# A change to a kernel

A Trainium2 kernel in raw Bass. Each change is traced through the code before it is run; then its result is given, and at the end why.

## The inputs

From the reference program:

~~~python
kernel_name = 'mk_conv_preact_d2_conv_nchw512_8e5964'
~~~

The reference program's inputs, by name, type and shape:

~~~text
x: float32 [2, 512, 64, 64]
L0_conv_dw_w: float32 [512, 1, 3, 3]
L0_conv_dw_b: float32 [512]
L0_conv_ln_g: float32 [512]
L0_conv_ln_b: float32 [512]
L0_conv_off_w: float32 [512, 288]
L0_conv_off_b: float32 [288]
L0_conv_mask_w: float32 [512, 144]
L0_conv_mask_b: float32 [144]
L0_conv_in_w: float32 [512, 512]
L0_conv_in_b: float32 [512]
L0_conv_out_w: float32 [512, 512]
L0_conv_out_b: float32 [512]
L1_conv_w_main: float32 [256, 512, 3, 3]
L1_conv_w_1x1: float32 [256, 512, 1, 1]
L1_conv_w31: float32 [256, 512, 1, 1]
L1_conv_bn31: float32 [4, 256]
L1_conv_w33: float32 [256, 256, 3, 3]
L1_conv_bn33: float32 [4, 256]
L1_conv_wa1: float32 [256, 512, 1, 1]
L1_conv_bna1: float32 [4, 256]
L1_conv_bna2: float32 [4, 256]
L1_conv_fuse_weight: float32 [4]
L1_conv_c_score: float32 [1024]
~~~

## The kernel

This version passes the check below. Parts that the changes do not touch are left out, as marked.

~~~python
from contextlib import ExitStack
import concourse.bass as bass
from concourse import mybir
ALU = mybir.AluOpType
ACT = mybir.ActivationFunctionType
AX_X = mybir.AxisListType.X
F32 = mybir.dt.float32
I32 = mybir.dt.int32
IMAGES, C, SIDE = 2, 512, 64
PIXELS = SIDE * SIDE
P = 128
CT = C // P
ROWS = 8
PX = ROWS * SIDE
CHUNKS = SIDE // ROWS
PAD = SIDE + 2
MAP = PAD * PAD
GROUPS, POINTS, GC = 16, 9, 32
GP = GROUPS * POINTS
OM = 3 * GP
TILES = PX // P
KG = TILES * GROUPS
REACH = 2.0
NEAR = 5
WIN = 8
CELL = WIN * WIN * GROUPS
BEFORE = 3
# ... lines 28 to 42 stand in the diff
TAPS = 9
DW_PE = 2
# ... lines 45 to 58 left out
TILE_A, TILE_B, TILE_O, SLOT_TILES = 0, 1, 2, 4
SPILLS = (1, 2)
PLANES, QROWS = 6, 4
# ... lines 62 to 65 left out
W_A, W_B = 0, 3 * PLANES * CT * P
W_O = W_B + 3 * PLANES * MT * P
W_COLS = W_O + CT * MID
UNITS_A = 3
UNITS = 6
# ... lines 71 to 75 left out
JOBS = [None] * 32
# ... lines 77 to 84 left out
class Chain:
    def __init__(self, eng, sem):
        self.eng, self.sem, self.base, self.n = eng, sem, 0, 0
# ... lines 88 to 90 left out
    def wait(self, back=0):
        self.eng.wait_ge(self.sem, self.base + self.n - back)
    def enter(self, i, per):
        self.start, self.per = self.base + self.n, per
# ... lines 95 to 98 left out
def conv_preact_program(nc, x, chan, in_w, in_b, wom, bom, out_w, w31, wmain_o, w33_o, w1_o, wa_o,
                        bn, fuse, score, score_col, consts, out):
    with ExitStack() as ctx:
        def sb(name, shape, dt=F32):
            return ctx.enter_context(nc.sbuf_tensor(name, shape, dt))
        def sem(name):
# ... lines 105 to 111 stand in the diff
        samp_d = dram("samp_d", [C, PIXELS])
        mid_d = [dram(f"mid_d{n}", [C * CHUNKS, PX]) for n in range(IMAGES)]
        w_d = dram("w_d", [P, W_COLS])
        w31s_d = dram("w31s_d", [P, MT * C])
        edge_d = dram("edge_d", [PAD, PAD])
# ... lines 117 to 125 left out
        rowidx = sb("rowidx", [P, SLOT_TILES + 1, IMAGES, CHUNKS], I32)
        jobidx = sb("jobidx", [P, 4, IMAGES], I32)
# ... lines 128 to 143 left out
        def views(*shapes):
            at, made = 0, []
# ... lines 146 to 162 left out
        ps = ctx.enter_context(nc.psum_tensor("ps", [P, 8, 512], F32))
# ... lines 164 to 168 left out
        zero_ready, zero_out, border_ready = sem("zero_ready"), sem("zero_out"), sem("border_ready")
# ... lines 170 to 183 left out
        fill_out, row_zero, w_zero = sem("fill_out"), sem("row_zero"), sem("w_zero")
        cell_zero, diag_ready, rstd_ps = sem("cell_zero"), sem("diag_ready"), sem("rstd_ps")
        dwd_ready, dw_ps, dw_sb = sem("dwd_ready"), sem("dw_ps"), sem("dw_sb")
        cell_out, cell_last, row_ready = sem("cell_out"), sem("cell_last"), sem("row_ready")
# ... lines 188 to 194 stand in the diff
        o_ps, x1_ready, x1_copied, x1_counted = sem("o_ps"), sem("x1_ready"), sem("x1_copied"), sem("x1_counted")
        x1_out = [sem("x1_out0"), sem("x1_out1")]
        l1o_in, l1a_in, l1b_in, tzero = sem("l1o_in"), sem("l1a_in"), sem("l1b_in"), sem("tzero")
        g_ps, g_free, v_ready, job_added = (sem(s) for s in ("g_ps", "g_free", "v_ready", "job_added"))
        res_in = [sem(f"res_in{k}") for k in range(4)]
# ... lines 200 to 207 stand in the diff
        far_step = [sem(f"far_step{n}") for n in range(IMAGES)]
        far_w = [sem(f"far_w{n}") for n in range(IMAGES)]
# ... lines 210 to 215 left out
        FAR_STEPS = CHUNKS * TILES * GROUPS
# ... lines 217 to 219 left out
        (wmain_sb, w33_sb, w1_sb, wa_sb, w31_raw, w31s, oh_a, oh_b, oh_o, sel33, bi9, sc_row, cmp_a, cmp_b, zeros,
         wstage, long_iota, prep) = views(
            [MT, TAPS * C], [MT, TAPS * MID], [MT, C], [MT, C], [CT, MID], [MT, C], [3, MT, P], [MT, P], [2, MT, MID],
            [TAPS, MT * P], [MT, TAPS * TAPS], [2 * C], [2 * C], [2 * C], [2 * C], [PLANES + 3, CT * P], [2 * C], [200])
        (in_w_sb, hc, wom_sb, bom_sb, in_b_sb, y, ge, xp, om, tents, cell_acc, prod, diag, dwd, cell_row) = views(
# ... lines 225 to 232 stand in the diff
            [W_B], [PLANES, QPX], [PLANES, CT * PLANE], [2, CT * PLANE], [4, QPX], [300], [CT, MID], [MT, PAD, PAD], [4, PX], [ROWS, PAD], [PX])
        u_b, lw = u_a[:, W_B // 2:], u_a[:, 0:TAPS * CT * P]
        u_o = msb.rearrange("p a f -> p (a f)")[:, 0:CT * MID]
        (clear_of_u, s_iota, s_w1, s_w31s, s_sel33, s_bi9, s_oh, s_main, s_33, s_slot, vb, edge, s_out) = views(
            [W_B], [P], [MT, C], [MT, C], [MT * P], [MT, TAPS * TAPS], [3, MT, P], [MT, C], [MT, MID], [3 * MT], [P], [PIXELS], [4, PX])
        assert 128 + 4 * C + MT * P + MT * 81 + 6 * P + 2 * C + MT * MID + 6 + P + PIXELS + 4 * PX <= PLANES * QPX + 8 * CT * PLANE + 4 * QPX + 300
# ... lines 239 to 246 left out
        fw = prep[:, 88:92]
        counts = prep[:, 92:96]
# ... lines 249 to 255 stand in the diff
        def held(eng, semaphore, value):
            eng.wait_ge(semaphore, value)
            eng.sem_inc(passed, 1)
        def barrier(eng, k):
            eng.drain().then_inc(phase_done, 1)
            eng.wait_ge(phase_done, 5 * k)
        def x1_rows(n, c):
# ... lines 263 to 285 stand in the diff
        block = ctx.enter_context(nc.Block())
        @block.sync
        def _(sp):
# ... lines 289 to 305 left out
            sp.dma_start(w33_sb, w33_o.rearrange("(o p) c -> p o c", p=P)).then_inc(small_w_in, 16)
            sp.dma_start(wmain_sb, wmain_o.rearrange("(o p) c -> p o c", p=P)).then_inc(main_w_in, 16)
# ... lines 308 to 314 stand in the diff
            sp.dma_start(w31s_d, w31s.rearrange("p o c -> p (o c)")).then_inc(side_out, 16)
            for u in range(UNITS):
                sp.wait_ge(wu_done, u + 1)
                tiles = CT if u < UNITS_A else MT
                at = u * PLANES * CT * P if u < UNITS_A else W_B + (u - UNITS_A) * PLANES * MT * P
                sp.dma_start(w_d[:, at:at + PLANES * tiles * P].rearrange("p (a f) -> p a f", a=PLANES),
                             wstage[:, 0:PLANES, 0:tiles * P]).then_inc(wp_out, 16)
            sp.wait_ge(wp_sb, GROUPS_W)
# ... lines 323 to 329 stand in the diff
                sp.dma_start(in_w_sb, in_w.rearrange("(t p) o -> p t o", p=P)).then_inc(l0w_in, 16)
# ... lines 331 to 333 left out
                def fill(c):
                    if n == 0:
                        for part in range(FILLS):
                            dst = bass.AP(tensor=cell_d.tensor, offset=c * (CHUNK_PAIRS * W_PAIR) + part * (P * 2 * C),
                                          ap=[[2 * C, P], [1, 2 * C]])
                            sp.dma_start(dst, zero_d).then_inc(fill_out, 16)
                fill(0)
# ... lines 341 to 361 stand in the diff
                    store_projection(c + 1, c + (n * CHUNKS + 1))
# ... lines 363 to 365 left out
                    store_cells(sp, c, c + n * CHUNKS, cell_out, 0)
                if n == 0:
                    sp.wait_ge(fill_out, CHUNKS * 16 * FILLS)
# ... lines 369 to 388 stand in the diff
                with sp.Fori(1, PAIRS // 8 - 1) as i:
# ... lines 390 to 396 stand in the diff
                with sp.If(flag > 0):
                    with sp.Fori(0, CHUNKS) as c:
                        sp.wait_ge(far_sb[n], led(c * KG))
                        sp.dma_start(f_om.rearrange("p a q f -> p (a q f)"), om_d[bass.ds(c, 1)].rearrange("a p f -> p (a f)")).then_inc(far_load[n], 16)
                        with sp.Fori(0, TILES) as k:
# ... lines 402 to 410 stand in the diff
                                sp.dma_start(dst, f_out[0:GC, :].rearrange("p (r x) -> p r x", r=2)).then_inc(far_out[n], 16)
                                held(sp, far_out[n], led(it * 16 + 16))
                    sp.wait_ge(far_out[n], led(16 * CHUNKS * TILES * GROUPS))
                    with sp.Fori(0, CHUNKS) as c:
                        held(sp, redo_out[n], led(after_far(16, c * 16)))
                        held(sp, redo_copied[n], after_far(8, c))
                        held(sp, redo_counted[n], after_far(1, c))
                        sp.dma_start(s_buf[:, 0], samp_d[:, bass.ds(c * PX, PX)].rearrange("(t p) f -> p t f", p=P)).then_inc(redo_in[n], 16)
                        sp.dma_start(x1_buf[:, 0], x[n, :, bass.ds(c * PX, PX)].rearrange("(t p) f -> p t f", p=P)).then_inc(redo_in[n], 16)
# ... lines 420 to 434 left out
        def _(pool):
            chain = Chain(pool, pool_step)
            pool.memset(zeros, 0.0).then_inc(zero_ready, 1)
            pool.wait_ge(zero_ready, 1)
            pool.dma_start(zero_d, zeros).then_inc(cell_last, 16)
# ... lines 440 to 448 left out
            for n in range(IMAGES):
# ... lines 450 to 455 left out
                pool.memset(cell_row, 0.0).then_inc(row_zero, 1)
                def clear_cells(c):
                    inverse_root(var[:, :], TILES, c + (POW_IMAGE * n + 3))
                    held(pool, row_ready, led(c * TILES + n * (CHUNKS * TILES)))
                    pool.memset(cell_acc, 0.0).then_inc(cell_zero, 1)
                clear_cells(0)
                with pool.Fori(1, CHUNKS) as c:
                    clear_cells(c)
                    if n == 0:
                        held(pool, fill_out, c * (16 * FILLS))
# ... lines 466 to 474 stand in the diff
                barrier(pool, ph(n, PH_FAR))
# ... lines 476 to 481 left out
                def gather(bm, cc, slot):
                    chain.did(pool.tensor_copy(jobidx[:, slot, :], rowidx[:, bm, :, bass.ds(cc, 1)].rearrange("p n a -> p (n a)")))
                    held(pool, pool_step, chain.base + chain.n)
                    pool.indirect_dma_start(
                        out=rbuf[:, slot, :], out_offset=None, in_=mid_d[n],
                        in_offset=bass.IndirectOffsetOnAxis(ap=jobidx[:, slot, 0:1], axis=0),
                        bounds_check=C * CHUNKS - 1, oob_is_err=False).then_inc(res_in[slot], 16)
                def scatter(slot, job):
                    held(pool, job_added, job + 5)
                    pool.indirect_dma_start(
                        out=out, out_offset=bass.IndirectOffsetOnAxis(ap=jobidx[:, slot, n:n + 1], axis=0),
                        in_=rbuf[:, slot, :], in_offset=None,
                        bounds_check=IMAGES * C * CHUNKS - 1, oob_is_err=False).then_inc(res_out[slot], 16)
                def four_jobs(quad):
                    for k in range(4):
                        if n * QUADS + quad:
                            held(pool, res_out[k], (n * QUADS + quad) * 16)
                        tile, chunk = JOBS[quad * 4 + k]
# ... lines 500 to 502 left out
                    scatter(2, (n * QUADS + quad) * 4 + 2)
                    scatter(3, (n * QUADS + quad) * 4 + 3)
                def spill(sk, quads):
# ... lines 506 to 509 left out
                    with pool.If(flag > 0):
# ... lines 511 to 518 stand in the diff
                                    in_offset=bass.IndirectOffsetOnAxis(ap=jobidx[:, k, 0:1], axis=0),
                                    bounds_check=C * CHUNKS - 1, oob_is_err=False).then_inc(s_.rows_in, 16)
                            held(pool, s_.dve, i * 4 + (S_DVE + 4))
                            for k in range(4):
                                pool.indirect_dma_start(
                                    out=out, out_offset=bass.IndirectOffsetOnAxis(ap=jobidx[:, k, n:n + 1], axis=0),
                                    in_=rbuf[:, k, :], in_offset=None,
                                    bounds_check=IMAGES * C * CHUNKS - 1, oob_is_err=False).then_inc(s_.rows_out, 16)
# ... lines 527 to 538 left out
        def _(act):
            chain = Chain(act, act_step)
            act.drain().then_inc(xp_sb, 2)
            for semaphore in (row_ready, *x1_out):
                act.sem_inc(semaphore, 1)
            act.drain().then_inc(s_free, 4)
            act.drain().then_inc(g_free, 4)
            act.drain().then_inc(x1_copied, 2)
# ... lines 547 to 558 left out
            for q in range(SEL_GROUPS):
                act.wait_ge(side_ps, MT + q + 1)
                taps = min(2, TAPS - 2 * q)
                act.activation(sel33[:, 2 * q:2 * q + taps, :], ps[:, 4 + q % 2, 0:taps * MT * P].rearrange("p (a f) -> p a f", a=taps),
                               ACT.Copy).then_inc(side_sb, 1)
            for g in range(GROUPS_W):
# ... lines 565 to 568 left out
                src = ps[:, g % 4, 0:CT * P if u < UNITS_A or u >= UNITS else MT * P]
# ... lines 570 to 587 left out
            for n in range(IMAGES):
                if n:
                    normalise(2 * n + 1)
                def head(c, cg):
# ... lines 592 to 605 left out
                    act.activation(diag, ps[:, 2, 0:PX], ACT.Square).then_inc(musq_done, 1)
                    for k in range(TILES):
                        act.wait_ge(xp_ps, led(TILES * cg + k + 1))
                        act.wait_ge(xp_out[k % 2], led(cg * (16 * TILES // 2) + 16 * (k // 2)))
                        act.activation(xp[:, k % 2, :], ps[:, k % 2, :], ACT.Copy).then_inc(xp_sb, 1)
                    act.wait_ge(ln_done, led(cg + 1))
                    for t in range(CT):
                        act.activation(y[:, t, :].rearrange("p (k r x) -> p k r x", k=TILES, r=2),
                                       by_tile(ge[:, t, :].rearrange("p (y x) -> p y x", y=ROWS)), ACT.Gelu, bias=chan_sb[:, t, 11:12], scale=chan_sb[:, t, 10:11]).then_inc(gelu_done, 1)
                def cells(c, cg, last):
# ... lines 616 to 626 left out
                    if not last:
                        head(c + 1, cg + 1)
                    act.wait_ge(cell_ready, led(cg + 1))
                    act.wait_ge(cell_out, led(cg * CELLS_OUT - n * CELLS_OUT))
# ... lines 631 to 645 stand in the diff
                    chain.enter(c, NEAR)
                    cells(c, c + n * CHUNKS, False)
# ... lines 648 to 650 left out
                def load_x_chunk(c, par, i):
                    held(act, x1_out[par], led((n * (CHUNKS // 2) + i) * 16))
                    held(act, x1_counted, c + (n * CHUNKS + 1))
                    act.dma_start(x1_buf[:, par], x[n, :, bass.ds(c * PX, PX)].rearrange("(t p) f -> p t f", p=P)).then_inc(x1_in[par], 16)
                def keep_x1(c, par):
                    act.wait_ge(x1_ready, c + (n * CHUNKS + 3))
                    for t in range(CT):
                        ins = act.activation(H4[:, t, bass.ds(c * ROWS + 1, ROWS), 1:SIDE + 1],
                                             x1_buf[:, par, t, :].rearrange("p (y x) -> p y x", y=ROWS), ACT.Copy)
# ... lines 660 to 682 stand in the diff
                collect(CHUNKS - 2, 0, CHUNKS // 2 - 1, False)
                collect(CHUNKS - 1, 1, CHUNKS // 2 - 1, False, CHUNK_PAIRS - 2)
                keep_x1(CHUNKS - 1, 1)
                for par in range(2):
                    act.wait_ge(x1_out[par], led(16 * (n + 1) * CHUNKS // 2))
# ... lines 688 to 713 left out
                def evict(tile, bias, first, q, jobs):
                    for pair in range(3):
                        act.wait_ge(g_ps, gbase + first + 3 * q + pair + 1)
                        if pair == 0:
                            act.wait_ge(job_added, jbase + jobs + 4)
                        src = ps[:, (3 * q + pair) % 4, :]
# ... lines 720 to 727 left out
                def spill(sk, jobs):
# ... lines 729 to 731 left out
                    with act.If(flag > 0):
                        act.dma_start(s_w31s.rearrange("p o c -> p (o c)"), w31s_d).then_inc(s_.raw_in, 16)
                        act.dma_start(s_w1, w1_o.rearrange("(o p) c -> p o c", p=P)).then_inc(s_.raw_in, 16)
                        act.dma_start(s_iota, consts[:, K_LONG:K_LONG + P]).then_inc(s_.raw_in, 16)
                        for ky in range(3):
                            src = bass.AP(tensor=edge_d.tensor, offset=ky * PAD, ap=[[1, 3], [PAD, SIDE], [1, SIDE]])
                            act.dma_start(edge[3 * ky:3 * ky + 3, :].rearrange("p (y x) -> p y x", y=SIDE), src).then_inc(s_.raw_in, 16)
                        for tap in range(TAPS):
                            held(act, s_.pe, 1 + 2 * tap) if tap else held(act, s_.raw_in, 96)
                            act.dma_start(s_main, wmain_o.rearrange("(o p) c -> p o c", p=P)[:, :, tap * C:(tap + 1) * C]).then_inc(s_.raw_in, 16)
                            act.dma_start(s_33, w33_o.rearrange("(o p) c -> p o c", p=P)[:, :, tap * MID:(tap + 1) * MID]).then_inc(s_.raw_in, 16)
                            act.wait_ge(s_.pe, 1 + 2 * tap + 1)
                            act.activation(s_sel33, ps[:, 4, 0:MT * P], ACT.Copy).then_inc(s_.act, 1)
                            act.wait_ge(s_.pe, 1 + 2 * tap + 2)
                            act.activation(lw[:, tap * CT * P:(tap + 1) * CT * P], ps[:, 5, :], ACT.Copy).then_inc(s_.act, 1)
                        act.activation(vb[0:TAPS, :], ps[0:TAPS, 7, 0:P], ACT.Copy).then_inc(s_.act, 1)
                        with act.Fori(0, CHUNKS // 4) as i:
                            for k in range(4):
                                act.wait_ge(s_.pe, i * 4 + (S_PE + k + 1))
                                act.wait_ge(s_.dve, i * 4 + S_DVE)
                                act.activation(s_out[:, k, :], ps[:, k, :], ACT.Identity, bias=prm[:, SLOT_TILES, V_BIAS:V_BIAS + 1],
                                               scale=prm[:, SLOT_TILES, V_SCALE:V_SCALE + 1]).then_inc(s_.act, 1)
# ... lines 754 to 764 left out
        def _(pe):
# ... lines 766 to 787 left out
            for q in range(SEL_GROUPS):
# ... lines 789 to 791 left out
                for tap in range(2 * q, min(2 * q + 2, TAPS)):
                    for m in range(MT):
                        at = (tap % 2 * MT + m) * P
# ... lines 795 to 811 left out
            for g in range(GROUPS_W):
# ... lines 813 to 821 left out
                elif u < UNITS:
                    for t in range(MT):
                        first = tap * MID + t * P
# ... lines 825 to 847 left out
            for n in range(IMAGES):
# ... lines 849 to 862 left out
                def cells(c, cg, last):
# ... lines 864 to 878 left out
                    pe.matmul(ps[:, 6, 0:PX], one_w, diag, start=True, stop=True).then_inc(rstd_ps, 1)
# ... lines 880 to 900 left out
                with pe.Fori(0, CHUNKS // 2) as pair:
                    for par in range(2):
                        i = pair * 2 + par
# ... lines 904 to 923 stand in the diff
                pe.wait_ge(far_ready, n + 1)
# ... lines 925 to 927 left out
                pe.wait_ge(flag_ready, n + 1)
# ... lines 929 to 935 stand in the diff
                            pe.wait_ge(far_cp[n], led(bb))
# ... lines 937 to 941 left out
                            if b == 0:
                                pe.wait_ge(far_sb[n], led(it))
# ... lines 944 to 975 left out
                def plane_products(first, u, tiles, v0):
                    for q in range(QUARTS):
                        for pair in range(3):
                            a = 3 * q + pair
                            pe.wait_ge(v_ready, n * V_IMAGE + v0 + a + 1)
                            pe.wait_ge(g_free, gbase + first + a + 1)
                            for half, plane in enumerate(PLANE_PAIRS[pair]):
                                v = vp[:, plane, 0:tiles * PLANE].rearrange("p (t y x) -> p t y x", t=tiles, x=PAD)
                                for k in range(3 * tiles):
                                    kx, t = k // tiles, k % tiles
                                    at = ((kx * PLANES + plane) * tiles + t) * P
# ... lines 987 to 989 left out
                def spill(sk, terms, groups):
# ... lines 991 to 993 left out
                    with pe.If(flag > 0):
                        pe.wait_ge(s_.dve, 1)
                        pe.wait_ge(s_.raw_in, 96)
# ... lines 997 to 1001 left out
                        for tap in range(TAPS):
                            pe.wait_ge(s_.raw_in, 96 + 32 * (tap + 1))
# ... lines 1004 to 1033 left out
        def _(dve):
# ... lines 1035 to 1078 left out
            def slot(kind, branch, first=()):
                at = slots[:, kind]
# ... lines 1081 to 1084 left out
            def beyond(kind, branch, room, first):
                step(dve.tensor_scalar(kept, slots[:, branch], room + 1.0, None, ALU.is_ge))
                at = slots[:, kind]
# ... lines 1088 to 1188 left out
            for n in range(IMAGES):
# ... lines 1190 to 1194 left out
                def depthwise(c):
                    for tap in range(TAPS):
                        for t in range(DW_PE, CT):
                            src = H4[:, t, bass.ds(c * ROWS + tap // 3, ROWS), tap % 3:tap % 3 + SIDE]
                            dst = y[:, t, :].rearrange("p (y x) -> p y x", y=ROWS)
# ... lines 1200 to 1294 left out
                def count(c, buf, counted):
                    for o in range(CT):
                        ins = dve.bn_stats(stats[:, o, bass.ds(c, 1), :].rearrange("p a s -> p (a s)"), buf[:, o, :])
                    ins.then_inc(counted, 1)
                def finish_chunk(c, par, i):
                    cg = c + n * CHUNKS
                    dve.wait_ge(o_ps, cg + 3)
                    dve.wait_ge(x1_in[par], i * 16 + 16 * (n * CHUNKS // 2 + 1))
# ... lines 1303 to 1309 stand in the diff
                dve.wait_ge(flag_ps, n + 1)
                dve.tensor_scalar(farflag[:, :], ps[:, 6, 0:1], 0.5, None, ALU.is_gt).then_inc(flag_ready, 1)
# ... lines 1312 to 1314 left out
                with dve.If(flag > 0):
# ... lines 1316 to 1323 left out
                    with dve.Fori(0, CHUNKS) as c:
                        outer = fc.base + fc.n + c * (TILES * (GROUPS * INNER + 1) + 1)
                        held(dve, far_load[n], c * 16 + 16)
                        with dve.Fori(0, TILES) as k:
                            with dve.Fori(0, GROUPS) as g:
                                it = c * KG + k * GROUPS + g
# ... lines 1330 to 1337 left out
                                for axis, dst in ((0, f_tx), (1, f_ty)):
                                    at = f_pos[:, axis * POINTS:(axis + 1) * POINTS].unsqueeze(2).to_broadcast([P, POINTS, SIDE])
# ... lines 1340 to 1345 left out
                                dve.wait_ge(far_mm[n], led(it * 8))
# ... lines 1347 to 1354 left out
                                for b in range(8):
                                    dve.wait_ge(far_tr[n], it * 8 + b + 1)
                                    dve.wait_ge(far_mm[n], led(it * 8 + b))
                                    dve.tensor_copy(f_col, ps[:, 4, :]).then_inc(far_cp[n], 1)
                                dve.wait_ge(far_mm[n], led(it * 8 + 8))
                                dve.wait_ge(far_out[n], led(it * 16))
                                dve.tensor_copy(f_out[0:GC, :], ps[0:GC, 5, 0:P]).then_inc(far_sb[n], 1)
                            dve.tensor_scalar(f_pos[:, POINTS:2 * POINTS], f_pos[:, POINTS:2 * POINTS], 1.0, None, ALU.add).then_inc(far_dve[n], 1)
                            dve.wait_ge(far_dve[n], outer + k * (GROUPS * INNER + 1) + (GROUPS * INNER + 1))
                        dve.tensor_scalar(f_pos[:, POINTS:2 * POINTS], f_pos[:, POINTS:2 * POINTS], float(ROWS - TILES), None, ALU.add).then_inc(far_dve[n], 1)
                        dve.wait_ge(far_dve[n], outer + (TILES * (GROUPS * INNER + 1) + 1))
# ... lines 1366 to 1393 left out
                def planes(src, tiles, q, freed):
# ... lines 1395 to 1399 left out
                    def d(k, t=None):
                        at = src[:, :, 16 * q + k:16 * q + k + 13:QROWS, :]
# ... lines 1402 to 1432 left out
                def rows_out(job, first, q, border):
# ... lines 1434 to 1600 left out
~~~

## The check

Each version is built for the chip and then run in the instruction-level simulator with its race detector on. The run must end, and the outputs must be finite and agree with the reference within bounds. A version can fail by a data race, a semaphore race, a deadlock, NaN or inf, wrong values, a read of memory that it has not written, or a refusal by the build. The simulator fills memory that was never written with NaN and refuses most reads of bytes that still belong to an earlier tile.

## Change 1, to the kernel above

~~~diff
--- before.py
+++ after.py
@@ -28,15 +28,21 @@
 PROWS = SIDE + 7
 EIGHT = 8
 REACHED = EIGHT + WIN - 2
-TG = WIN // 2 * GROUPS
+QUAD = 4
+TG = WIN // QUAD * GROUPS
 W_SOURCE = REACHED * EIGHT * TG
-W_ROW = 2 * W_SOURCE
+W_ROW = QUAD * W_SOURCE
 W_EIGHT = 2 * W_ROW
 W_PAIR = SIDE // EIGHT * W_EIGHT
+BLOCK = 24
+BLOCKS = tuple(min(BLOCK, SIDE - at) for at in range(0, SIDE, BLOCK))
+REACH_X = BLOCK + WIN - 2
+KROWS = QUAD * REACH_X
+PITCH = 80
 PAIRS = SIDE // 2
-SOURCE_PAIRS = PAIRS + WIN // 2 - 1
+SOURCE_QUADS = PAIRS + 2
 CHUNK_PAIRS = ROWS // 2
-LOADS = SIDE // EIGHT
+EMPTY = [(at, min(2, end - at)) for start, end in ((0, BEFORE), (BEFORE + SIDE, PITCH)) for at in range(start, end, 2)]
 PLACE = (0, 2, 1, 3)
 MID = C // 2
 BRANCHES, MT = 4, MID // P
@@ -105,7 +111,7 @@
             return ctx.enter_context(nc.semaphore(name))
         def dram(name, shape):
             return nc.dram_tensor(name, shape, F32, kind="Internal").ap()
-        proj_d = dram("proj_d", [PROWS, SIDE, C])
+        proj_d = dram("proj_d", [PROWS, PITCH, C])
         cell_d = dram("cell_d", [PAIRS, W_PAIR])
         zero_d = dram("zero_d", [P, 2 * C])
         om_d = dram("om_d", [CHUNKS, P, TILES * OM])
@@ -188,7 +194,7 @@
         mask_ready, om_out = sem("mask_ready"), sem("om_out")
         xp_ps, xp_sb, xp_out = sem("xp_ps"), sem("xp_sb"), [sem("xp_out0"), sem("xp_out1")]
         p_in = [sem(f"p_in{k}") for k in range(8)]
-        w_in = [sem(f"w_in{k}") for k in range(2)]
+        w_in = [[sem(f"w_in{k}_{b}") for b in range(len(BLOCKS))] for k in range(2)]
         w_free, s_free = sem("w_free"), sem("s_free")
         outw_in, flag_ps, flag_ready, far_ready = sem("outw_in"), sem("flag_ps"), sem("flag_ready"), sem("far_ready")
         x1_in = [sem("x1_in0"), sem("x1_in1")]
@@ -200,8 +206,8 @@
         res_out = [sem(f"res_out{k}") for k in range(4)]
         class Spill:
             def __init__(self, k, n):
-                self.pe, self.act, self.dve, self.idx, self.raw_in, self.rows_in, self.rows_out = (
-                    sem(f"spill_{what}{k}_{n}") for what in ("pe", "act", "dve", "idx", "raw_in", "rows_in", "rows_out"))
+                self.pe, self.act, self.dve, self.raw_in, self.rows_in, self.rows_out = (
+                    sem(f"spill_{what}{k}_{n}") for what in ("pe", "act", "dve", "raw_in", "rows_in", "rows_out"))
         spills = {(k, n): Spill(k, n) for k in SPILLS for n in range(IMAGES)}
         S_PE, S_ACT, S_DVE = 1 + 2 * TAPS, 2 * TAPS + 1, 2
         far_load = [sem(f"far_load{n}") for n in range(IMAGES)]
@@ -225,8 +231,10 @@
             [CT, C], [CT, PX], [CT, OM], [OM], [C], [CT, PX], [CT, PX], [2, C], [3, POINTS, KG],
             [2, POINTS, NEAR, KG], [WIN, WIN, KG], [2, NEAR, NEAR, KG], [PX], [DW_PE, TAPS, P], [TILES, CELL])
         (w_first, p_ring, w_second, out_w_sb, s_buf, x1_buf) = views(
-            [2, SIDE, WIN // 2, GROUPS], [8, C], [2, SIDE, WIN // 2, GROUPS], [CT, C], [2, CT, PX], [2, CT, PX])
-        w_ring = (w_first, w_second)
+            [2 * SIDE * TG], [8, len(BLOCKS), C], [2 * SIDE * TG], [CT, C], [2, CT, PX], [2, CT, PX])
+        w_flat = (w_first, w_second)
+        w_ring = [[w[:, 2 * BLOCK * TG * b:2 * BLOCK * TG * b + 2 * px * TG].rearrange("p (e q t g) -> p e q t g", e=2, t=WIN // QUAD, g=GROUPS)
+                   for b, px in enumerate(BLOCKS)] for w in w_flat]
         (f_om, f_tx, f_ty, f_wt, f_tmp, f_x, f_col, f_out, f_pos) = views(
             [3, POINTS, KG], [POINTS, SIDE], [POINTS, SIDE], [SIDE, SIDE], [SIDE, SIDE], [SIDE // 2, GC], [512], [P], [2 * POINTS])
         (u_a, msb, vp, vt, sums, spill_room, w31_sb, T, rbuf, vsum, hsum) = views(
@@ -249,7 +257,7 @@
         over_c, over_o, total_a = prep[:, 96:97], prep[:, 97:98], prep[:, 98:99]
         slots = prep[:, 100:112].rearrange("p (k o) -> p k o", k=KINDS)
         kept = prep[:, 112:114]
-        CELLS_OUT = 16 * TILES * EIGHT
+        CELLS_OUT = 16 * TILES * 2 * EIGHT
         FILLS = CHUNK_PAIRS * W_PAIR // (P * 2 * C)
         def led(count):
             return count + 1
@@ -263,23 +271,26 @@
             return bass.AP(tensor=mid_d[n].tensor, offset=c * PX, ap=[[PIXELS, P], [P * PIXELS, CT], [1, PX]])
         def by_tile(v):
             return v.rearrange("p (r k) x -> p k r x", k=TILES)
-        def load_weights(eng, chunk, pair, slot, h):
-            for b in range(LOADS):
-                low, high = max(EIGHT * b - 3, 0), min(EIGHT * b - 3 + REACHED, SIDE)
-                src = bass.AP(tensor=cell_d.tensor,
-                              offset=chunk * (CHUNK_PAIRS * W_PAIR) + (pair // 4 * (CHUNK_PAIRS * W_PAIR) + PLACE[pair % 4] * W_PAIR + b * W_EIGHT + h * W_SOURCE + (low - (EIGHT * b - 3)) * (EIGHT * TG)),
-                              ap=[[EIGHT * TG, high - low], [W_ROW, 2], [1, EIGHT * TG]])
-                dst = w_ring[slot][h * SIDE + low:h * SIDE + high, :, EIGHT * b:EIGHT * (b + 1)].rearrange("p e q t g -> p e (q t g)")
-                eng.dma_start(dst, src).then_inc(w_in[slot], 16)
-        def store_cells(eng, c, cg, out_of, h):
+        def load_weights(eng, chunk, pair, slot, block, half):
+            for b in range(BLOCKS[block] // EIGHT):
+                for h in (2 * half, 2 * half + 1):
+                    src = bass.AP(tensor=cell_d.tensor,
+                                  offset=chunk * (CHUNK_PAIRS * W_PAIR) + (pair // 4 * (CHUNK_PAIRS * W_PAIR) + PLACE[pair % 4] * W_PAIR
+                                                                           + (block * (BLOCK // EIGHT) + b) * W_EIGHT + h * W_SOURCE),
+                                  ap=[[EIGHT * TG, REACHED], [W_ROW, 2], [1, EIGHT * TG]])
+                    at = h * REACH_X + EIGHT * b
+                    dst = w_ring[slot][block][at:at + REACHED, :, EIGHT * b:EIGHT * (b + 1)].rearrange("p e q t g -> p e (q t g)")
+                    eng.dma_start(dst, src).then_inc(w_in[slot][block], 16)
+        def store_cells(eng, c, cg, out_of, half):
             for k in range(TILES):
                 eng.wait_ge(row_ready, led(cg * TILES + (k + 1)))
-                for q in range(EIGHT):
-                    at = PLACE[k // 2] * W_PAIR + k % 2 * W_ROW + h * W_SOURCE + q * (EIGHT * TG + TG)
-                    dst = bass.AP(tensor=cell_d.tensor, offset=c * (CHUNK_PAIRS * W_PAIR) + at,
-                                  ap=[[W_EIGHT, P // EIGHT], [EIGHT * TG, WIN - 1], [1, TG]])
-                    src = cell_row[q:P - EIGHT + q + 1:EIGHT, k, :].rearrange("p (e h f) -> p e h f", e=WIN, h=2)[:, 0:WIN - 1, h]
-                    eng.dma_start(dst, src).then_inc(out_of, 16)
+                for h in (2 * half, 2 * half + 1):
+                    for q in range(EIGHT):
+                        at = PLACE[k // 2] * W_PAIR + k % 2 * W_ROW + h * W_SOURCE + q * (EIGHT * TG + TG)
+                        dst = bass.AP(tensor=cell_d.tensor, offset=c * (CHUNK_PAIRS * W_PAIR) + at,
+                                      ap=[[W_EIGHT, P // EIGHT], [EIGHT * TG, WIN - 1], [1, TG]])
+                        src = cell_row[q:P - EIGHT + q + 1:EIGHT, k, :].rearrange("p (e h f) -> p e h f", e=WIN, h=QUAD)[:, 0:WIN - 1, h]
+                        eng.dma_start(dst, src).then_inc(out_of, 16)
         PH_CELLS, PH_SAMPLE, PH_FAR, PH_OUT, PH_L1 = range(5)
         def ph(n, k):
             return 2 + 5 * n + k
@@ -308,7 +319,9 @@
             sp.wait_ge(zero_ready, 1)
             sp.dma_start(edge_d, zeros[0:PAD, 0:PAD]).then_inc(edge_zero, 16)
             for r in (*range(BEFORE), *range(SIDE + BEFORE, PROWS)):
-                sp.dma_start(proj_d[r], zeros[0:SIDE, 0:C]).then_inc(zero_out, 16)
+                sp.dma_start(proj_d[r], zeros[0:PITCH, 0:C]).then_inc(zero_out, 16)
+            for first, columns in EMPTY:
+                sp.dma_start(proj_d[:, first:first + columns, :].rearrange("r x c -> r (x c)"), zeros[0:PROWS, 0:columns * C]).then_inc(zero_out, 16)
             sp.wait_ge(edge_zero, 16)
             sp.dma_start(edge_d[1:SIDE + 1, 1:SIDE + 1], one_w[0:SIDE, 0:SIDE]).then_inc(side_out, 16)
             sp.wait_ge(side_sb, MT)
@@ -323,7 +336,7 @@
             sp.dma_start(w_d[:, W_O:W_COLS].rearrange("p (a f) -> p a f", a=2), wstage[:, 0:2, :]).then_inc(wp_out, 16)
             sp.wait_ge(side_out, 32)
             sp.wait_ge(wp_out, 16 * (UNITS + 1))
-            sp.wait_ge(zero_out, 16 * (PROWS - SIDE))
+            sp.wait_ge(zero_out, 16 * (PROWS - SIDE + len(EMPTY)))
             sp.wait_ge(cell_last, 16)
             barrier(sp, 1)
             for n in range(IMAGES):
@@ -341,21 +354,25 @@
                 def store_projection(c, cg):
                     for k in range(TILES):
                         sp.wait_ge(xp_sb, cg * TILES + (k + 1 + 2))
-                        dst = bass.AP(tensor=proj_d.tensor, offset=c * (ROWS * SIDE * C) + (BEFORE + k) * (SIDE * C),
-                                      ap=[[TILES * SIDE * C, 2], [C, SIDE], [1, C]])
+                        dst = bass.AP(tensor=proj_d.tensor, offset=c * (ROWS * PITCH * C) + (BEFORE + k) * (PITCH * C) + BEFORE * C,
+                                      ap=[[TILES * PITCH * C, 2], [C, SIDE], [1, C]])
                         sp.dma_start(dst, xp[:, k % 2, :]).then_inc(xp_out[k % 2], 16)
                 def store_offsets(c, cg):
                     sp.wait_ge(mask_ready, cg + 1)
                     sp.dma_start(om_d[bass.ds(c, 1)].rearrange("a p f -> p (a f)"), om.rearrange("p a q f -> p (a q f)")).then_inc(om_out, 16)
-                def load_pair(m, slot):
-                    sp.dma_start(p_ring[:, slot, :], proj_d[bass.ds(m * 2, 2)].rearrange("y x c -> (y x) c")).then_inc(p_in[slot], 16)
-                def feed(i, s, pair, weights):
+                def load_quad(m, slot):
+                    for b in range(len(BLOCKS)):
+                        src = bass.AP(tensor=proj_d.tensor, offset=m * (2 * PITCH * C) + b * (BLOCK * C),
+                                      ap=[[PITCH * C, QUAD], [C, REACH_X], [1, C]])
+                        sp.dma_start(p_ring[0:KROWS, slot, b, :], src).then_inc(p_in[slot], 16)
+                def feed(i, s, quad, weights):
                     r = i * 8 + s
-                    sp.wait_ge(w_free, r + (n * PAIRS + 1))
-                    if weights:
-                        load_weights(sp, i * 2, s + 2, s % 2, 0)
-                    if pair:
-                        load_pair(r + 8, s)
+                    for b in range(len(BLOCKS)):
+                        sp.wait_ge(w_free, r * len(BLOCKS) + (n * PAIRS * len(BLOCKS) + b + 1))
+                        if weights:
+                            load_weights(sp, i * 2, s + 2, s % 2, b, 0)
+                    if quad:
+                        load_quad(r + 8, s)
                 store_projection(0, n * CHUNKS)
                 with sp.Fori(0, CHUNKS - 1) as c:
                     store_offsets(c, c + n * CHUNKS)
@@ -369,20 +386,24 @@
                 for par in range(2):
                     sp.wait_ge(xp_out[par], led(16 * (n + 1) * CHUNKS * TILES // 2))
                 sp.wait_ge(om_ready, led((n + 1) * CHUNKS))
-                for m in range(7):
-                    load_pair(m, m)
+                for m in range(3):
+                    load_quad(m, m)
                 sp.wait_ge(cell_out, led(CELLS_OUT * (n + 1) * (CHUNKS - 1)))
                 sp.wait_ge(cell_last, 16 + CELLS_OUT * (CHUNKS - 1 + n * (CHUNKS + 1)))
                 sp.wait_ge(w_zero, n * 3 + 1)
-                for h in range(2):
-                    load_weights(sp, 0, 0, 0, h)
+                for b in range(len(BLOCKS)):
+                    for half in range(2):
+                        load_weights(sp, 0, 0, 0, b, half)
                 store_offsets(CHUNKS - 1, (n + 1) * CHUNKS - 1)
                 sp.wait_ge(om_out, led(16 * (n + 1) * CHUNKS))
                 barrier(sp, ph(n, PH_CELLS))
                 sp.dma_start(out_w_sb, out_w.rearrange("(t p) o -> p t o", p=P)).then_inc(outw_in, 16)
-                load_pair(7, 7)
+                load_quad(3, 3)
                 sp.wait_ge(w_zero, n * 3 + 3)
-                load_weights(sp, 0, 1, 1, 0)
+                for b in range(len(BLOCKS)):
+                    load_weights(sp, 0, 1, 1, b, 0)
+                for m in range(4, 8):
+                    load_quad(m, m)
                 for s in range(8):
                     feed(0, s, True, True)
                 sp.wait_ge(cell_last, 16 + CELLS_OUT * (n + 1) * (CHUNKS + 1))
@@ -390,7 +411,7 @@
                     for s in range(8):
                         feed(i, s, True, True)
                 for s in range(8):
-                    feed(PAIRS // 8 - 1, s, s + PAIRS < SOURCE_PAIRS, s + 2 < 8)
+                    feed(PAIRS // 8 - 1, s, s + PAIRS < SOURCE_QUADS, s + 2 < 8)
                 barrier(sp, ph(n, PH_SAMPLE))
                 sp.wait_ge(flag_ready, n + 1)
                 flag = sp.value_load(farflag[0:1, 0:1], min_val=0, max_val=1)
@@ -402,9 +423,10 @@
                             with sp.Fori(0, GROUPS) as g:
                                 it = c * KG + k * GROUPS + g
                                 sp.wait_ge(far_sb[n], led(it))
-                                src = bass.AP(tensor=proj_d.tensor, offset=g * GC + BEFORE * SIDE * C,
-                                              ap=[[C, P], [2 * SIDE * C, SIDE // 2], [1, GC]])
-                                sp.dma_start(f_x, src).then_inc(far_w[n], 16)
+                                for h in range(2):
+                                    src = bass.AP(tensor=proj_d.tensor, offset=g * GC + ((BEFORE + h) * PITCH + BEFORE) * C,
+                                                  ap=[[C, SIDE], [2 * PITCH * C, SIDE // 2], [1, GC]])
+                                    sp.dma_start(f_x[h * SIDE:(h + 1) * SIDE], src).then_inc(far_w[n], 16)
                                 sp.wait_ge(far_sb[n], led(it + 1))
                                 dst = bass.AP(tensor=samp_d.tensor, offset=g * (GC * PIXELS) + c * PX + k * SIDE,
                                               ap=[[PIXELS, GC], [TILES * SIDE, 2], [1, SIDE]])
@@ -466,9 +488,9 @@
                     store_cells(pool, c - 1, c + (n * CHUNKS - 1), cell_last, 1)
                 pool.wait_ge(xp_ps, led(TILES * CHUNKS * (n + 1)))
                 pool.wait_ge(om_ready, led(CHUNKS * (n + 1)))
-                pool.memset(w_ring[0], 0.0).then_inc(w_zero, 1)
+                pool.memset(w_flat[0], 0.0).then_inc(w_zero, 1)
                 barrier(pool, ph(n, PH_CELLS))
-                pool.memset(w_ring[1][:, 1], 0.0).then_inc(w_zero, 1)
+                pool.memset(w_flat[1][:, SIDE * TG:], 0.0).then_inc(w_zero, 1)
                 for h in range(2):
                     store_cells(pool, CHUNKS - 1, (n + 1) * CHUNKS - 1, cell_last, h)
                 barrier(pool, ph(n, PH_SAMPLE))
@@ -511,8 +533,8 @@
                         pool.wait_ge(s_.dve, S_DVE)
                         with pool.Fori(0, CHUNKS // 4) as i:
                             for k in range(4):
-                                pool.tensor_copy(jobidx[:, k, :], rowidx[:, SLOT_TILES, :, bass.ds(i * 4 + k, 1)].rearrange("p n a -> p (n a)")).then_inc(s_.idx, 1)
-                            held(pool, s_.idx, i * 4 + 4)
+                                pool.tensor_copy(jobidx[:, k, :], rowidx[:, SLOT_TILES, :, bass.ds(i * 4 + k, 1)].rearrange("p n a -> p (n a)"))
+                            pool.drain()
                             for k in range(4):
                                 pool.indirect_dma_start(
                                     out=rbuf[:, k, :], out_offset=None, in_=mid_d[n],
@@ -631,15 +653,11 @@
                     held(act, cell_last, cg * CELLS_OUT + (n * CELLS_OUT + 16))
                     act.wait_ge(row_zero, n + 1)
                     for k in range(TILES):
-                        for h in range(2):
-                            dst = cell_row[:, k].rearrange("p (e h t g) -> p e h t g", e=WIN, h=2, g=GROUPS)[:, :, h]
-                            src = cell_acc.rearrange("p e (t h) (k g) -> p e t h k g", h=2, g=GROUPS)[:, :, :, :, k]
-                            if k % 2 == 0:
-                                ins = act.activation(dst, src[:, :, :, h], ACT.Copy)
-                            elif h == 0:
-                                ins = act.activation(dst[:, :, 1:], src[:, :, 0:WIN // 2 - 1, 1], ACT.Copy)
-                            else:
-                                ins = act.activation(dst, src[:, :, :, 0], ACT.Copy)
+                        dst = cell_row[:, k].rearrange("p (e h t g) -> p e h t g", e=WIN, h=QUAD, g=GROUPS)
+                        src = cell_acc.rearrange("p e d (k g) -> p e d k g", g=GROUPS)[:, :, :, k]
+                        odd = k % 2
+                        act.activation(dst[:, :, odd:, 0], src[:, :, 0:QUAD - odd], ACT.Copy)
+                        ins = act.activation(dst[:, :, :, 1], src[:, :, QUAD - odd:2 * QUAD - odd], ACT.Copy)
                         ins.then_inc(row_ready, 1)
                 head(0, n * CHUNKS)
                 with act.Fori(0, CHUNKS - 1) as c:
@@ -660,23 +678,32 @@
                     ins.then_inc(x1_copied, 1)
                     held(act, x1_copied, c + (n * CHUNKS + 3))
                     act.dma_start(x1_rows(n, c), x1_buf[:, par]).then_inc(x1_out[par], 16)
-                def collect(c, par, i, first, weights=CHUNK_PAIRS):
+                def collect(c, par, i, first, weights=CHUNK_PAIRS, late=False):
                     cg = c + n * CHUNKS
-                    load_x_chunk(c, par, i)
+                    if not late:
+                        load_x_chunk(c, par, i)
                     act.wait_ge(o_ps, cg + 1)
+                    last = len(BLOCKS) - 1
                     for pr in range(CHUNK_PAIRS):
-                        act.wait_ge(w_free, cg * CHUNK_PAIRS + pr + 1)
+                        for b in range(last):
+                            act.wait_ge(w_free, (cg * CHUNK_PAIRS + pr) * len(BLOCKS) + (b + 1))
+                            if pr < weights:
+                                load_weights(act, c, pr + 2, pr % 2, b, 1)
+                        act.wait_ge(w_free, (cg * CHUNK_PAIRS + pr) * len(BLOCKS) + len(BLOCKS))
                         act.activation(s_buf[:, par, :, pr * P:(pr + 1) * P],
                                        ps[:, pr, :].rearrange("p (t f) -> p t f", t=CT), ACT.Copy).then_inc(s_free, 1)
                         if pr < weights:
-                            load_weights(act, c, pr + 2, pr % 2, 1)
+                            load_weights(act, c, pr + 2, pr % 2, last, 1)
                         if pr == 1 and not first:
                             keep_x1(c - 1, 1 - par)
+                    if late:
+                        act.wait_ge(cell_last, 16 + CELLS_OUT * (n + 1) * (CHUNKS + 1))
+                        load_x_chunk(c, par, i)
                 act.wait_ge(w_zero, n * 3 + 3)
-                load_weights(act, 0, 1, 1, 1)
+                for b in range(len(BLOCKS)):
+                    load_weights(act, 0, 1, 1, b, 1)
                 collect(0, 0, 0, True)
-                act.wait_ge(cell_last, 16 + CELLS_OUT * (n + 1) * (CHUNKS + 1))
-                collect(1, 1, 0, False)
+                collect(1, 1, 0, False, late=True)
                 with act.Fori(1, CHUNKS // 2 - 1) as i:
                     for par in range(2):
                         collect(i * 2 + par, par, i, False)
@@ -904,20 +931,22 @@
                         for pr in range(CHUNK_PAIRS):
                             s = par * CHUNK_PAIRS + pr
                             pe.wait_ge(s_free, i * 4 + (n * 4 * CHUNKS + pr + 1))
-                            pe.wait_ge(w_in[pr % 2], pair * (8 * 16 * LOADS) + 2 * 16 * LOADS * (s // 2 + 1 + n * PAIRS // 2))
-                            for t in range(WIN // 2):
-                                slot, uses = (s + t) % 8, (s + t) // 8 + 1
-                                before = n * len(range(slot, SOURCE_PAIRS, 8))
-                                pe.wait_ge(p_in[slot], pair * 16 + 16 * (uses + before))
-                            for ct in range(CT):
-                                for t in range(WIN // 2):
-                                    slot = (s + t) % 8
-                                    for j in range(4):
-                                        g = ct * 4 + j
-                                        ins = pe.matmul(ps[j * GC:(j + 1) * GC, pr, ct * P:(ct + 1) * P],
-                                                        p_ring[:, slot, g * GC:(g + 1) * GC], w_ring[pr % 2][:, :, :, t, g],
-                                                        start=(t == 0), stop=(t == WIN // 2 - 1))
-                            ins.then_inc(w_free, 1)
+                            for t in range(WIN // QUAD):
+                                slot, uses = (s + 2 * t) % 8, (s + 2 * t) // 8 + 1
+                                before = n * len(range(slot, SOURCE_QUADS, 8))
+                                pe.wait_ge(p_in[slot], pair * (16 * len(BLOCKS)) + 16 * len(BLOCKS) * (uses + before))
+                            for b, px in enumerate(BLOCKS):
+                                loads = 16 * QUAD * px // EIGHT
+                                pe.wait_ge(w_in[pr % 2][b], pair * (4 * loads) + loads * (s // 2 + 1 + n * PAIRS // 2))
+                                for ct in range(CT):
+                                    for t in range(WIN // QUAD):
+                                        slot = (s + 2 * t) % 8
+                                        for j in range(4):
+                                            g = ct * 4 + j
+                                            dst = ps[j * GC:(j + 1) * GC, pr, ct * P:(ct + 1) * P].rearrange("p (e x) -> p e x", e=2)
+                                            ins = pe.matmul(dst[:, :, b * BLOCK:b * BLOCK + px], p_ring[0:KROWS, slot, b, g * GC:(g + 1) * GC],
+                                                            w_ring[pr % 2][b][0:KROWS, :, :, t, g], start=(t == 0), stop=(t == WIN // QUAD - 1))
+                                ins.then_inc(w_free, 1)
                         pe.wait_ge(s_free, i * 4 + (n * 4 * CHUNKS + 4 + 4))
                         pe.wait_ge(x1_ready, i + (n * CHUNKS + 2))
                         project(s_buf[:, par], o_ps)
@@ -929,7 +958,7 @@
                 flag = pe.value_load(farflag[0:1, 0:1], min_val=0, max_val=1)
                 with pe.If(flag > 0):
                     with pe.Fori(0, CHUNKS * TILES * GROUPS) as it:
-                        pe.wait_ge(far_w[n], it * 16 + 16)
+                        pe.wait_ge(far_w[n], it * 32 + 32)
                         pe.wait_ge(far_step[n], it + 1)
                         for b in range(8):
                             bb = it * 8 + b
@@ -1303,7 +1332,7 @@
                     residual_out(c, x1_buf[:, par], x1_ready)
                     dve.wait_ge(x1_ready, cg + 3)
                     count(c, x1_buf[:, par], x1_counted)
-                dve.memset(w_ring[1][:, 0], 0.0).then_inc(w_zero, 1)
+                dve.memset(w_flat[1][:, 0:SIDE * TG], 0.0).then_inc(w_zero, 1)
                 with dve.Fori(0, CHUNKS // 2) as i:
                     for par in range(2):
                         finish_chunk(i * 2 + par, par, i)
~~~

### Trace

1. Diff in order.
 - Constants: QUAD=4, TG 64→32, W_ROW from QUAD, BLOCKS, REACH_X=30, KROWS=120, PITCH=80, SOURCE_QUADS=34, EMPTY.
 - `proj_d` is [71, 80, 512].
 - `w_in` becomes 2×3 semaphores; four `spill_idx` ones go.
 - Views `w_first`, `p_ring`, `w_second`; `w_ring` is now a nested list.
 - `CELLS_OUT` doubles; `load_weights` and `store_cells` take a half.
 - SP prologue: wider zero rows, new EMPTY stores, new `zero_out` count.
 - SP feeding: `load_quad`, `feed`, `f_x` in two DMAs.
 - Pool and DVE memsets on `w_flat`; spill uses `pool.drain()`.
 - ACT: `cell_row` copies, `collect` with `late`.
 - PE: blocked matmuls, `p_in`, `w_in`, `w_free`, `far_w` counts.

2. Constants. W_SOURCE = 14·8·32 = 3584, W_ROW = 4·3584 = 14336, the same as 2·7168. W_PAIR stays 229376 and FILLS stays 4·229376/131072 = 7. BLOCKS = (24, 24, 16). The last block reads columns 48..77, below 80. Quad 33 reads rows 66..69, below 71. Geometry holds.

3. Prologue zeros. Does any pair of writes to `proj_d` overlap? The loop `for r in (*range(BEFORE), *range(SIDE + BEFORE, PROWS))` stores `proj_d[r]`, all 80 columns, for rows 0..2 and 67..70. EMPTY is (0,2),(2,1),(67,2),(69,2),(71,2),(73,2),(75,2),(77,2),(79,1), nine entries. Each stores `proj_d[:, first:first + columns, :]`, all 71 rows. The first row DMA writes row 0, columns 0..79. The first EMPTY DMA writes rows 0..70, columns 0..1, so row 0, columns 0..1 are written twice. The same happens at all seven padded rows for 16 padded columns.

4. Is there an order between them? All sixteen are issued by SP, each `.then_inc(zero_out, 16)`, and the first wait on `zero_out` is `sp.wait_ge(zero_out, 16 * (PROWS - SIDE + len(EMPTY)))` = 256, after all are issued. The wait just below is on `edge_zero`, which concerns `edge_d` only. The Trainium skill's DMA page says two DMAs on one queue are not ordered in their writes; only the completion semaphore orders them. The kernel obeys that for `edge_d`: it waits for 16 before overwriting its interior. Both writers here put 0.0, so values are unharmed, but these are two writes to the same DRAM bytes that nothing orders. In the former code the row stores were disjoint.

5. Does the 256 count then release correctly? 7+9 DMAs of 16 = 256. Source `zeros[0:71, 0:1024]` fits its 2·C columns. Later projection stores are behind barrier 1. Closed.

6. SBUF layout. `w_first` 0..4096, `p_ring` 8·3·512=12288 to 16384, `w_second` to 20480; the old sum 8192+4096+8192 is also 20480. Do early quads 0..2 overwrite live cell-phase data? They fill 4096..8704: `wom_sb`, biases, most of `y`. Formerly Pool cleared through 8192 after `xp_ps` and `om_ready`, and SP wrote from 8192. SP now has waited for both `xp_out` and `om_ready`, and the former implies the projections were evicted. Reader lines for some biases are left out, but the region and completion conditions are no weaker. Quads 3..7 (8704..16384) follow the barrier.

7. Weights. Block rows are h·30+8b for 14 rows: b=0 0..13, b=1 8..21, b=2 16..29, columns 8b..8b+7, disjoint bytes. Block floats 1536+1536+1024=4096 fill `w_flat`. The memsets cover 0..4095 and both halves of slot 1; loads wait for `w_zero`. Rows 22..29 of the last block stay zero against zero columns. No unwritten byte is read by 0:120.

8. `w_in`. Block 0 gets 3·4 DMAs of 16 = 192 per pair. The PE's loads = 16·4·24/8 = 192; block 2 gives 128. At s=0 it waits 192, at s=2 384, next trip +768; image 1 adds 16·192. A next load needs `w_free` of that block, after the PE wait, so no early increment can stand in. `w_free`: pair 0 gives 1,2,3; pair 31 gives 94..96; SP and ACT formulas agree.

9. `p_in`. Three DMAs give 48. Quad m serves pairs m−2 and m, and `feed` reloads slot s after all three increments of pair r. s=6, t=1 uses slot 0 with uses 2. The last feed loads s=0,1 only, giving five loads in slots 0,1 and four elsewhere, equal to `len(range(slot, 34, 8))`. No deadlock.

10. PE operands. Output [32,2,px] against moving [120,2,px]; N is 48 or 32, inside one bank. Per quadrant j, t=0 starts and t=1 adds before the next start there, so the bank-wide bit clear harms nothing. ACT reads bank pr only after the third `w_free`.

11. `cell_row`. Even rows: d=0..3 to t=0, d=4..7 to t=1. Odd rows: d=0..2 to h=1..3, d=3..6 to t=1, with h=0,t=0 left from the memset. This matches quad rows 4t+h. Stores: 4·2·8·16 = 1024 = CELLS_OUT for each half; `cell_last` totals per image 9·1024, matching the waits.

12. `late`. `x1_buf[:,1]` spans 28672..30720 and overlaps `cell_row` from 29488. The `cell_last` wait still precedes `load_x_chunk(1)`. Pool's last stores do not depend on ACT's chunk 1, and `keep_x1(0)` needs chunk 0 only. No cycle.

13. Far path: two 16 increments against `it * 32 + 32`; partitions h·64+x match the old two-row source. Spill: `pool.drain()` replaces the index wait; the skill's PSUM page states that drain waits for the idle engine. Semaphore total is +4−4.

14. Forecast. Arithmetic, counts and lifetimes come out consistent. The outstanding fault is the doubly written corner of `proj_d`, unconditional and met in the prologue. A race over DRAM is the likely first failure; a pass remains possible if same-queue equal-value writes go unreported.

Verdict before the run: it fails with a data race (chance of passing: 41 in 100).

### Result

The version failed with a data race.

~~~text
RaceCondition: Single-core race (core 0)
WRITE(proj_d) without proper synchronization with prior op WRITE(proj_d) that updates zero_out to 16, but this WRITE only waited on zero_out >= 0. Both are SDMA packets (numbered per (queue, engine) ring, over the whole run, in the order their producers registered them): prior is packets on HWDGE queue of SP (qSPDynamicHW) engines 0,1,2,3,4,5,6,7,8,9,10,11,12,13,14,15 (#17 on engine 0); current is packets on HWDGE queue of SP (qSPDynamicHW) engines 0 (#24 on engine 0): same ring (engine 0), but no packet from #17 up to (not including) #24 carries DMB or WB, and a bit on the later packet itself [cut]
Prior Instruction I-76 :  SP DMACopy out=[dt.float32@proj_d_set:[[512, 80], [1, 512]]] in=[dt.float32@R_set+25506:[[33590, 80], [1, 512]]] queue=qSPDynamicHW mode=Copy oob_is_err=True cce_op=AluOpType.bypass single_packet=False ant_dge_precooked=True  update:S[zero_out]+=16
Current Instruction I-83 :  SP DMACopy out=[dt.float32@proj_d_set:[[40960, 71], [1, 1024]]] in=[dt.float32@R_set+25506:[[33590, 71], [1, 1024]]] queue=qSPDynamicHW mode=Copy oob_is_err=True cce_op=AluOpType.bypass single_packet=False ant_dge_precooked=True  update:S[zero_out]+=16
~~~

## Trying a fix

Step 3 found it. Prior I-76, 80 runs of 512, is the last full row store of `proj_d`; current I-83, 71 rows of 1024, is an `EMPTY` store through the same row. The printed message is cut. The column stores must name only the 64 rows between the bands.

~~~diff
--- before.py
+++ after.py
@@ -322,5 +322,5 @@
                 sp.dma_start(proj_d[r], zeros[0:PITCH, 0:C]).then_inc(zero_out, 16)
             for first, columns in EMPTY:
-                sp.dma_start(proj_d[:, first:first + columns, :].rearrange("r x c -> r (x c)"), zeros[0:PROWS, 0:columns * C]).then_inc(zero_out, 16)
+                sp.dma_start(proj_d[BEFORE:BEFORE + SIDE, first:first + columns, :].rearrange("r x c -> r (x c)"), zeros[0:SIDE, 0:columns * C]).then_inc(zero_out, 16)
             sp.wait_ge(edge_zero, 16)
             sp.dma_start(edge_d[1:SIDE + 1, 1:SIDE + 1], one_w[0:SIDE, 0:SIDE]).then_inc(side_out, 16)
~~~

Full rows 0..2 and 67..70 and the column strips of rows 3..66 now share no byte and still cover the whole border, corners included. Nine strips and seven rows keep the `zero_out` total at 256, and no space is added. The risk is a later fault that the prologue race hid, such as the spill's `pool.drain()` in place of its index semaphore. The traced counts agree, so a pass is the likelier end. Chance of passing: 71 in 100.

The patched version passed the check.

The pass confirms that the crossing of row and column stores was the only fault the check met; the patched version was not run on a chip. The patch cures the fault, adds no wait and gives up no part of the change. "the last full row store" is false: the message says that I-76 updates `zero_out` to 16, so it is the first store on that semaphore, row 0. Seven row stores precede the first `EMPTY` store, and I-76 is seven before I-83, which fits. No other printed place needs mending.

## Why change 1 failed

The rule that decides the case is in the message and in the Trainium skill's DMA page: one queue or ring does not order two writes. Before the change `proj_d` was padded in rows alone, so its zero stores were disjoint and needed no order.

A chip would likely not be harmed by this pair (not run there). Both writes carry 0.0 from `zeros`, and 256 is awaited before barrier 1, so either order leaves zeros.

The trace in hindsight. The forecast was right, and steps 3 and 4 decided it. Step 14's doubt, whether "same-queue equal-value writes go unreported", is settled: they are reported. Step 6 leaned partly on left-out reader lines for the biases. The patched version leaves the places of steps 6 to 13 unchanged, so its pass supports their finding no fault, in the simulator only. That includes the spill's `pool.drain()`, which the try named as its risk, as far as the check's inputs reach it.

To carry over. When a buffer gains padding on a second axis, intersect the new border stores with the old ones at the corners. DMAs that write the same bytes need a completion wait between them or disjoint ranges, even on one queue and with equal values.
